# A change to a kernel

A Trainium2 kernel in raw Bass. Each change is traced through the code before it is run; then its result is given, and at the end why.

## The inputs

From the reference program:

~~~python
kernel_name = 'mk_gnn_resnorm_d2_gnn_r8_9c3471'
~~~

The reference program's inputs, by name, type and shape:

~~~text
x: float32 [6250, 256]
src: int32 [100000]
dst: int32 [100000]
edge_attr_64: float32 [100000, 64]
L0_gnn_eps: float32 []
L0_gnn_ee_w1: float32 [64, 256]
L0_gnn_ee_b1: float32 [256]
L0_gnn_ee_w2: float32 [256, 256]
L0_gnn_ee_b2: float32 [256]
L0_gnn_w1: float32 [256, 1024]
L0_gnn_b1: float32 [1024]
L0_gnn_g1: float32 [1024]
L0_gnn_be1: float32 [1024]
L0_gnn_w2: float32 [1024, 1024]
L0_gnn_b2: float32 [1024]
L0_gnn_g2: float32 [1024]
L0_gnn_be2: float32 [1024]
L0_gnn_w3: float32 [1024, 256]
L0_gnn_b3: float32 [256]
L0_gnn_bn_g: float32 [256]
L0_gnn_bn_b: float32 [256]
L1_gnn_W: float32 [256, 256]
L1_gnn_att: float32 [4, 128]
~~~

## The kernel

This version passes the check below. Parts that the changes do not touch are left out, as marked.

~~~python
from contextlib import ExitStack
import concourse.bass as bass
from concourse import mybir
ALU = mybir.AluOpType
ACT = mybir.ActivationFunctionType
AX = mybir.AxisListType
F32 = mybir.dt.float32
I32 = mybir.dt.int32
BF16 = mybir.dt.bfloat16
F32R = mybir.dt.float32r
P = 128
N_NODES, N_EDGES = 6250, 100000
D, EDIM, EMB, H = 256, 64, 256, 1024
HEADS, C = 4, 64
NODE_TILES = -(-N_NODES // P)
EDGE_TILES = -(-N_EDGES // P)
BATCH = 7
UNIT = 2
AHEAD = 4
GROUP = 6
PAD_TILES = 2 * AHEAD * GROUP
ALL_TILES = EDGE_TILES + PAD_TILES
B_HIGH, B_LOW = 64, 96
TILE_ROWS = -(-EDGE_TILES // P)
GROW = C + 1
PARTS = 3
TABLE = HEADS * GROW + HEADS * PARTS // 2
BIG = 2.0 ** 100
BANKS = 3
DIV_GROUP = float(65536 // GROUP + 1)
FAR = 1000.0
LN_EPS = 1e-5
SLOPE = 0.2
DEN_EPS = 1e-16
MANY = 1 << 20
COUNT_ROW = {UNIT: 1, GROUP: 3}
class Chain:
    def __init__(self, eng, sem):
        self.eng, self.sem, self.base, self.count = eng, sem, None, 0
    def note(self, ins):
        self.count += 1
        ins.then_inc(self.sem, 1)
        return self.count
    def reach(self, count):
        self.eng.wait_ge(self.sem, count if self.base is None else self.base + count)
    def step(self, ins):
        self.reach(self.note(ins))
    def enter(self):
        self.reg = self.eng.alloc_register(f"{self.sem.name}_count")
        self.eng.reg_mov(self.reg, self.count)
        self.before = self.count
    def begin(self):
        self.base, self.count = self.eng.snap(self.reg, min_val=0, max_val=MANY * 64), 0
    def end(self):
        self.eng.reg_add(self.reg, self.reg, self.count)
    def leave(self, trips):
        self.count, self.base = self.before + trips * self.count, None
class Walk:
    def __init__(self, eng, plan, name, size=UNIT):
        self.eng, self.plan, self.size = eng, plan, size
        self.row = COUNT_ROW[size]
        self.tile = eng.alloc_register(f"{name}_tile")
        self.node = eng.alloc_register(f"{name}_node")
        self.left = eng.alloc_register(f"{name}_left")
        eng.reg_mov(self.node, 0)
        eng.reg_load(self.tile, plan[0:1, 0, 0:1])
        eng.reg_load(self.left, plan[0:1, self.row, 0:1])
    def place(self):
        return (self.eng.snap(self.tile, min_val=0, max_val=ALL_TILES - self.size),
                self.eng.snap(self.node, min_val=0, max_val=NODE_TILES))
    def advance(self):
        eng = self.eng
        eng.reg_add(self.tile, self.tile, self.size)
        eng.reg_add(self.left, self.left, -1)
        with eng.If_eq(self.left, 0):
            eng.reg_add(self.node, self.node, 1)
            node = eng.snap(self.node, min_val=0, max_val=NODE_TILES)
            eng.reg_load(self.tile, self.plan[0:1, 0, bass.ds(node, 1)])
            eng.reg_load(self.left, self.plan[0:1, self.row, bass.ds(node, 1)])
class Rounds:
    def __init__(self, eng, plan, name, size=UNIT):
        self.eng, self.name, self.size = eng, name, size
        self.reg = eng.alloc_register(f"{name}_round")
        eng.reg_mov(self.reg, 1)
        self.trips = eng.value_load(plan[0:1, COUNT_ROW[size] + 1, 0:1], min_val=1, max_val=MANY)
        self.now = [1, 2, 3]
    def begin(self):
        n = self.eng.snap(self.reg, min_val=1, max_val=MANY)
        self.now = [n, self.eng.snap(n + 1), self.eng.snap(n + 2)]
    def end(self):
        self.eng.reg_add(self.reg, self.reg, 1)
    def seen(self, sems, at, k=None):
        sem = sems[at % AHEAD] if k is None else sems[self.size * (at % AHEAD) + k]
        self.eng.wait_ge(sem, self.now[1 + at // AHEAD])
    def landed(self, sems, at, k=None):
        sem = sems[at % AHEAD] if k is None else sems[self.size * (at % AHEAD) + k]
        self.eng.wait_ge(sem, self.now[at // AHEAD] * 16)
def bass_gnn_resnorm(nc, x, srcT, dstT, dst_rows, eaT, eps, ee_w1, ee_b1, ee_w2, ee_b2, w1, b1, g1T,
                     be1T, w2, b2, g2T, be2T, w3, b3, bn_g, bn_b, gat_wT, att_src, att_dst, out):
    with ExitStack() as ctx:
        def sb(name, shape, dt=F32):
            return ctx.enter_context(nc.sbuf_tensor(name, shape, dt))
        in_phase = []
        def phase_sem(name):
            in_phase.append(nc.alloc_semaphore(name))
            return in_phase[-1]
        def end_phase():
            nc.clear_and_free_semaphores(in_phase)
            nc.all_engine_barrier()
            in_phase.clear()
        table = nc.dram_tensor("wh_table", (NODE_TILES * P, TABLE), F32, kind="Internal").ap()
        x1_dram = nc.dram_tensor("x1_rows", (NODE_TILES * P, D), F32, kind="Internal").ap()
# ... lines 113 to 136 left out
        score_dst = sb("score_dst", [P, NODE_TILES + 1, HEADS])
        z_max = sb("z_max", [P, NODE_TILES + 1, HEADS])
        SUM0 = D + EMB + 1
        sums = sb("sums", [P, (NODE_TILES + 1) * SUM0])
        sum0 = sums[:, :].rearrange("p (b f) -> p b f", f=SUM0)
        SUM1 = HEADS * GROW
        sum1 = sums[:, 0:(NODE_TILES + 1) * SUM1].rearrange("p (b f) -> p b f", f=SUM1)
        SPARE = (NODE_TILES + 1) * SUM1
        ARENA = 7000
        def phase_arena(own, columns=ARENA):
            arenas.append(f"arena{len(arenas)}")
            return own.enter_context(nc.sbuf_tensor(arenas[-1], [P, columns], F32))
        arenas = []
        def take(tensor, at, shape):
            n = 1
            for s in shape:
                n *= s
            v = tensor[:, at[0]:at[0] + n]
            at[0] += n
            if len(shape) == 2:
                return v.rearrange("p (a b) -> p a b", b=shape[1])
            if len(shape) == 3:
                return v.rearrange("p (a b c) -> p a b c", b=shape[1], c=shape[2])
            return v
        first = ExitStack()
        arena = phase_arena(first)
        at_raw = [ARENA - 2 * EMB]
        ee_w1_raw, ee_b1_raw = take(arena, at_raw, [EMB]), take(arena, at_raw, [EMB])
        with ExitStack() as own:
            at = [0]
            dst_f = take(arena, at, [TILE_ROWS, P])
            dst_neg = take(arena, at, [TILE_ROWS, P])
            hi, lo = take(arena, at, [TILE_ROWS]), take(arena, at, [TILE_ROWS])
            tile_no, tile_back = take(arena, at, [TILE_ROWS]), take(arena, at, [TILE_ROWS])
            base_lo, base_hi = take(arena, at, [NODE_TILES]), take(arena, at, [NODE_TILES])
            above, meets = take(arena, at, [NODE_TILES]), take(arena, at, [NODE_TILES])
            ranges, ranges_all = take(arena, at, [2, NODE_TILES]), take(arena, at, [2, NODE_TILES])
            firsts, counts = take(arena, at, [NODE_TILES]), take(arena, at, [NODE_TILES])
            total, wanted = take(arena, at, [1]), take(arena, at, [NODE_TILES])
            counts_i = own.enter_context(nc.sbuf_tensor("counts_i", [1, NODE_TILES + 1], I32))
            rows_i = sums[:, ALL_TILES:ALL_TILES + TILE_ROWS * P].bitcast(I32).rearrange("p (c e) -> p c e", e=P)
            cols_i = sums[:, 0:ALL_TILES].bitcast(I32)
            plan_in, loaded, weights_in = phase_sem("plan_in"), phase_sem("loaded"), phase_sem("weights_in")
            made = phase_sem("made")
            ranged = phase_sem("ranged")
            reduced = phase_sem("reduced")
            own_steps, pool_steps = phase_sem("plan_steps"), phase_sem("const_steps")
            iota_made = phase_sem("iota_made")
            POOL_ZEROS = ALL_TILES + TILE_ROWS * P
            ACT_ZEROS = sums.shape[1] - (sums.shape[1] - POOL_ZEROS) // 2 // P * P
            block = own.enter_context(nc.Block())
            @block.scalar
            def _(act):
                act.wait_ge(iota_made, 1)
                to = sums[:, ACT_ZEROS:].rearrange("p (n e) -> p n e", e=P)
                nc.scalar.activation(to, iota_row[:, :].rearrange("p (o e) -> p o e", o=1).to_broadcast(
                    [P, to.shape[1], P]), ACT.Copy, scale=0.0)
            def every_partition(row, n):
                return row.rearrange("(o n) -> o n", o=1).to_broadcast([P, n])
            @block.sync
            def _(sp):
# ... lines 198 to 207 left out
                for to, of in [(ee_w2s, ee_w2), (w1s, w1), (w2s, w2), (w3s, w3), (gat_w, gat_wT)]:
                    sp.dma_start(to[:, :, :], of.rearrange("(k p) n -> p k n", p=P)).then_inc(weights_in, 16)
                for to, of in [(g1s, g1T), (be1s, be1T), (g2s, g2T), (be2s, be2T)]:
                    sp.dma_start(to[:, :], of).then_inc(weights_in, 16)
                for to, of in [(b1_all, b1), (b2_all, b2), (ee_b2_all, ee_b2), (b3_all, b3),
                               (bn_g_all, bn_g), (bn_b_all, bn_b), (att_s, att_src), (att_d, att_dst)]:
                    sp.dma_start(to[:, :], every_partition(of, to.shape[1])).then_inc(weights_in, 16)
            @block.gpsimd
            def _(pool):
# ... lines 217 to 227 left out
                for n, c in enumerate((LN_EPS, -0.5, -1.0, 0.0)):
                    g.memset(powers[:, n:n + 1], c)
                g.memset(ident[:, :], 0.0).then_inc(pool_steps, 1)
                pool.wait_ge(pool_steps, 1)
                g.affine_select(out=ident[:, :], in_=ident[:, :], compare_op=ALU.not_equal, fill=1.0, base=0,
                                pattern=[[-1, P]], channel_multiplier=1)
                g.memset(sums[:, POOL_ZEROS:ACT_ZEROS], 0.0)
                pool.wait_ge(ranged, 1)
                g.partition_all_reduce(ranges_all, ranges, P, bass.bass_isa.ReduceOp.max).then_inc(reduced, 1)
            @block.vector
            def _(dve):
# ... lines 239 to 252 left out
                for c in range(TILE_ROWS):
# ... lines 254 to 257 left out
                    chain.step(v.scalar_tensor_tensor(ranges[:, 1, :], meets, tile_no[:, c:c + 1],
                                                      ranges[:, 1, :], ALU.mult, ALU.max))
                v.tensor_copy(total[0:1, :], total_zero(v, chain, total)).then_inc(ranged, 1)
                dve.wait_ge(reduced, 1)
                r = ranges_all[0:1, :, :]
                chain.step(v.tensor_scalar(firsts[0:1, :], r[:, 0, :], -1.0, FAR, ALU.mult, ALU.add))
                v.tensor_scalar(plan[0:1, 0, 0:NODE_TILES], firsts[0:1, :], float(EDGE_TILES), None, ALU.min)
                chain.step(v.scalar_tensor_tensor(counts[0:1, :], r[:, 0, :], -FAR, r[:, 1, :], ALU.add, ALU.add))
                v.memset(plan[0:1, 0, NODE_TILES:], EDGE_TILES)
                for size, times, shift in ((UNIT, 1.0, 1), (GROUP, DIV_GROUP, 16)):
                    row = COUNT_ROW[size]
                    chain.step(v.tensor_scalar(wanted[0:1, :], counts[0:1, :], 1.0, float(size - 1), ALU.max,
                                               ALU.add))
                    chain.step(v.tensor_scalar(counts_i[0:1, 0:NODE_TILES], wanted[0:1, :], times, None, ALU.mult))
                    chain.step(v.tensor_scalar(plan[0:1, row, 0:NODE_TILES], counts_i[0:1, 0:NODE_TILES], shift,
                                               None, ALU.logical_shift_right))
                    v.memset(plan[0:1, row, NODE_TILES:], MANY)
                    chain.step(v.tensor_reduce(total[0:1, :], plan[0:1, row, 0:NODE_TILES], AX.X, ALU.add))
                    chain.step(v.tensor_scalar(counts_i[0:1, 0:1], total[0:1, :], float(AHEAD - 1), None, ALU.add))
                    chain.step(v.tensor_scalar(plan[0:1, row + 1, 0:1], counts_i[0:1, 0:1], 2, None,
                                               ALU.logical_shift_right))
                v.memset(sums[:, 0:POOL_ZEROS], 0.0)
        with ExitStack() as own:
            split_steps = phase_sem("split_steps")
            block = own.enter_context(nc.Block())
            @block.vector
            def _(dve):
                v, chain = nc.vector, Chain(dve, split_steps)
                v.memset(ee_whb[EDIM:, :].bitcast(F32), 0.0)
                v.tensor_copy(ee_whb[0:EDIM, :], ee_w1_raw[0:EDIM, :])
                chain.step(v.tensor_copy(ee_whl[:, :], ee_w1_raw))
                v.tensor_tensor(ee_whl[EDIM:, :], ee_w1_raw[EDIM:, :], ee_whl[EDIM:, :].bitcast(F32), ALU.subtract)
                high, low = slice(B_HIGH, B_HIGH + 1), slice(B_LOW, B_LOW + 1)
                v.tensor_copy(ee_whb[high, :], ee_b1_raw[high, :])
                chain.step(v.tensor_copy(ee_whb[low, :], ee_b1_raw[low, :]))
                v.tensor_tensor(ee_whb[low, :], ee_b1_raw[low, :], ee_whb[low, :].bitcast(F32), ALU.subtract)
                v.tensor_scalar(self_row[:, 0:EMB], self_row[:, 0:EMB], 0.0, None, ALU.max)
                v.memset(self_row[:, EMB:], 1.0)
                v.tensor_scalar(eps2[:, :], eps2[:, :], 2.0, None, ALU.add)
                v.tensor_copy(ident_bf[:, :], ident[:, :])
        first.close()
        with ExitStack() as own:
            arena, at = phase_arena(own, ARENA - 2 * 2 * UNIT * P), [0]
            xg = take(arena, at, [AHEAD * UNIT, D])
            hid = take(arena, at, [2, UNIT, (EMB + 2)])
            ea = take(arena, at, [AHEAD, UNIT * P])
            ea_high, ea_low = [own.enter_context(nc.sbuf_tensor(name, [P, 2, UNIT * P], F32R))
                               for name in ("ea_high", "ea_low")]
            hits = take(arena, at, [AHEAD, UNIT, P])
            rel = take(arena, at, [2, UNIT])
            idx = [own.enter_context(nc.sbuf_tensor(f"idx{u}", [P, UNIT], I32)) for u in range(AHEAD)]
            ps_hid = [own.enter_context(nc.psum_tensor(f"ps_hid{i}", [P, UNIT, EMB], F32)) for i in range(2)]
            ps_sum = [own.enter_context(nc.psum_tensor(f"ps_sum{i}", [P, 2, 512], F32)) for i in range(2)]
            def many(name, n=AHEAD):
                return [phase_sem(f"{name}{i}") for i in range(n)]
            ea_in, xg_in = [many("ea_in"), many("ea_in_again")], many("xg_in", AHEAD * UNIT)
            high_set, low_set = many("high_set"), many("low_set")
            rel_set, hits_set = many("rel_set"), many("hits_set")
            hid_mm, hid_set, sum_mm, sum_out = many("hid_mm"), many("hid_set"), many("sum_mm"), many("sum_out")
            ones_set = phase_sem("ones_set")
            idx_set = many("idx_set")
            block = own.enter_context(nc.Block())
            @block.sync
            def _(sp):
                rounds, walk = Rounds(sp, plan, "ea"), Walk(sp, plan, "ea")
                def load(p):
                    tile, _ = walk.place()
                    rounds.seen(low_set, p - AHEAD)
                    for q in range(2):
                        sp.dma_start(ea[q * EDIM:(q + 1) * EDIM, p % AHEAD, :],
                                     eaT[:, bass.ds(tile * P, UNIT * P)]).then_inc(ea_in[q][p % AHEAD], 16)
                    walk.advance()
                load(0)
# ... lines 331 to 338 left out
            def _(pool):
# ... lines 340 to 343 left out
                def index(p):
                    tile, _ = walk.place()
                    rounds.seen(sum_mm, p - AHEAD)
                    g.tensor_copy(idx[p % AHEAD][:, :], src_cols[:, bass.ds(tile, UNIT)]).then_inc(
                        idx_set[p % AHEAD], 1)
                def gather(p):
                    rounds.seen(idx_set, p)
                    walk.advance()
                    for k in range(UNIT):
                        g.indirect_dma_start(xg[:, UNIT * (p % AHEAD) + k, :], None, x,
                                             bass.IndirectOffsetOnAxis(ap=idx[p % AHEAD][:, k:k + 1], axis=0)
                                             ).then_inc(xg_in[UNIT * (p % AHEAD) + k], 16)
# ... lines 356 to 372 left out
                def high(p):
                    for q in range(2):
                        rounds.landed(ea_in[q], p)
                    rounds.seen(hid_mm, p - 2)
                    rounds.seen(low_set, p - 2)
                    nc.scalar.activation(ea_high[:, p % 2, :], ea[:, p % AHEAD, :], ACT.Copy).then_inc(
                        high_set[p % AHEAD], 1)
                def relu(p):
                    rounds.seen(hid_mm, p)
                    rounds.seen(sum_mm, p - 2)
                    nc.scalar.activation(hid[:, p % 2, :, 0:EMB], ps_hid[p % 2][:, :, :],
                                         ACT.Relu).then_inc(hid_set[p % AHEAD], 1)
# ... lines 385 to 398 left out
                def hidden(p):
                    rounds.seen(high_set, p)
                    rounds.seen(low_set, p)
                    rounds.seen(hid_set, p - 2)
                    for k in range(UNIT):
                        tile = slice(k * P, (k + 1) * P)
                        nc.tensor.matmul(ps_hid[p % 2][:, k, :], ea_high[:, p % 2, tile], ee_whl[:, :],
                                         start=True, stop=False)
                        mm = nc.tensor.matmul(ps_hid[p % 2][:, k, :], ea_low[:, p % 2, tile], ee_whb[:, :],
                                              start=False, stop=True)
                    mm.then_inc(hid_mm[p % AHEAD], 1)
# ... lines 410 to 427 left out
            def _(dve):
# ... lines 429 to 435 left out
                before = dve.alloc_register("node_before")
                def low(p):
                    rounds.seen(high_set, p)
                    rounds.seen(hid_mm, p - 2)
                    v.tensor_tensor(ea_low[0:EDIM, p % 2, :], ea[0:EDIM, p % AHEAD, :],
                                    ea_high[0:EDIM, p % 2, :].bitcast(F32), ALU.subtract).then_inc(
                                        low_set[p % AHEAD], 1)
                def compare(p):
                    rounds.seen(hits_set, p - 2)
                    tile, node = walk.place()
                    v.tensor_tensor(rel[:, p % 2, :], dst_cols[:, bass.ds(tile, UNIT)],
                                    node_base[:, bass.ds(node, 1)].to_broadcast([P, UNIT]),
                                    ALU.subtract).then_inc(rel_set[p % AHEAD], 1)
                    node_before = dve.snap(before, min_val=0, max_val=NODE_TILES)
                    dve.reg_mov(before, walk.node)
                    rounds.seen(rel_set, p)
                    rounds.seen(sum_mm, p - AHEAD)
                    for k in range(UNIT):
                        ins = v.tensor_scalar(hits[:, p % AHEAD, k, :], iota_row[:, :], rel[:, p % 2, k:k + 1],
                                              None, ALU.is_equal)
                    ins.then_inc(hits_set[p % AHEAD], 1)
                    walk.advance()
                    return node_before
                dve.reg_mov(before, 0)
                low(0)
                low(1)
                compare(0)
                with dve.Fori(0, rounds.trips):
                    rounds.begin()
                    for u in range(AHEAD):
                        node = compare(u + 1)
                        low(u + 2)
                        rounds.seen(sum_mm, u)
                        rounds.seen(sum_out, u - 1)
                        to = sum0[:, bass.ds(node, 1), :].rearrange("p a f -> p (a f)")
                        v.tensor_tensor(to[:, 0:D + EMB].rearrange("p (a f) -> p a f", a=2),
                                        to[:, 0:D + EMB].rearrange("p (a f) -> p a f", a=2),
                                        ps_sum[u % 2][:, :, 0:EMB], ALU.add)
                        v.tensor_tensor(to[:, D + EMB:], to[:, D + EMB:], ps_sum[u % 2][:, 1, EMB:EMB + 1],
                                        ALU.add).then_inc(sum_out[u], 1)
                    rounds.end()
        end_phase()
        node_mlp(nc, locals())
        end_phase()
        attention(nc, locals())
        end_phase()
        output_norm(nc, locals())
def total_zero(v, chain, total):
    chain.step(v.memset(total[0:1, :], 0.0))
    return total[0:1, :]
def norm_factors(g, chain, mv, powers):
    mean, var, scale, shift = [mv[:, :, c:c + 1].rearrange("p n o -> p (n o)") for c in range(4)]
    eps, root, minus = [powers[:, c:c + 1].to_broadcast([P, mv.shape[1]]) for c in range(3)]
    chain.step(g.tensor_tensor(scale, var, eps, ALU.add))
    g.tensor_tensor(shift, mean, minus, ALU.mult)
    chain.step(g.tensor_tensor(scale, scale, root, ALU.pow))
    return g.tensor_tensor(shift, shift, scale, ALU.mult)
def node_mlp(nc, env):
    e, phase_sem = env, env["phase_sem"]
    take, sum0 = e["take"], e["sum0"]
    KH, KD = H // P, D // P
    STEPS = 5
    with ExitStack() as own:
        def sem(name):
            return phase_sem(name)
        def ps(name, shape):
            return own.enter_context(nc.psum_tensor(name, shape, F32))
        arena, at = e["phase_arena"](own), [0]
        edge_sum = take(arena, at, [EMB + 1])
        edge_sumT = take(arena, at, [KD, P])
        xa, xc = take(arena, at, [D]), take(arena, at, [D])
        h0, hT = take(arena, at, [D]), take(arena, at, [KD, P])
        a1, a2 = take(arena, at, [H]), take(arena, at, [H])
        a1T, a2T = take(arena, at, [KH, P]), take(arena, at, [KH, P])
        y, x1, x1T = take(arena, at, [D]), take(arena, at, [D]), take(arena, at, [KD, P])
        wh_row = take(arena, at, [TABLE])
        wh = wh_row[:, 0:HEADS * GROW].rearrange("p (h c) -> p h c", h=HEADS)
        wh_scores = wh[:, :, C:GROW].rearrange("p h c -> p (h c)")
        wh_parts = wh_row[:, HEADS * GROW:].bitcast(BF16)
        rest = take(arena, at, [HEADS])
        prod = take(arena, at, [D])
        st1, st2 = take(arena, at, [2, 6]), take(arena, at, [2, 6])
        mv1, mv2, mvx = take(arena, at, [4]), take(arena, at, [4]), take(arena, at, [4])
        ps_e = ps("ps_e", [P, 2, D])
        ps_x = ps("ps_x", [P, 2, D])
        ps_1 = ps("ps_1", [P, 2, 512])
        ps_2 = ps("ps_2", [P, 2, 512])
        ps_n = ps("ps_n", [P, KH, P])
        (xa_in, xc_in, edge_set, edge_t, edge_c, e_mm, h_set, h_t, h_c, a1_mm, a1_out, a1_set, a1_n,
         a1_t, a1_c, a2_mm, a2_out, a2_set, a2_n, a2_t, a2_c, y_mm, x1_set, x1_t, x1_c, wh_mm, wh_set,
         x1_stored, wh_stored, xc_used, h0_used, steps, a1_var, a2_var, y_var, y_set, x1_var, x1_fac,
         parts_set, pool_steps) = [sem(f"s_{n}") for n in (
            "xa_in xc_in edge_set edge_t edge_c e_mm h_set h_t h_c a1_mm a1_out a1_set a1_n a1_t a1_c "
            "a2_mm a2_out a2_set a2_n a2_t a2_c y_mm x1_set x1_t x1_c wh_mm wh_set x1_stored "
            "wh_stored xc_used h0_used dve_steps a1_var a2_var y_var y_set x1_var x1_fac parts_set pool_steps").split()]
        def pipeline(eng, body, chain=None, last=NODE_TILES):
            for i in range(STEPS - 1):
                body(i)
            if chain:
                chain.enter()
            with eng.Fori(STEPS - 1, last) as i:
                i = eng.snap(i, min_val=STEPS - 1, max_val=last - 1)
                if chain:
                    chain.begin()
                body(i)
                if chain:
                    chain.end()
            if chain:
                chain.leave(last - STEPS + 1)
            for i in range(last, NODE_TILES + STEPS - 1):
                body(i)
        def runs(i, lag):
            return not isinstance(i, int) or 0 <= i - lag < NODE_TILES
        def past(i, n=0):
            return not isinstance(i, int) or i - n > 0
        def rows(dram, i):
            return dram[bass.ds(i * P, P), :]
        block = own.enter_context(nc.Block())
        @block.sync
        def _(sp):
            def body(i):
# ... lines 557 to 569 left out
                if runs(i, 4):
                    t = i - 4
                    sp.wait_ge(parts_set, t + 1)
                    sp.dma_start(rows(e["table"], t), wh_row).then_inc(wh_stored, 16)
            pipeline(sp, body)
# ... lines 575 to 577 left out
        def _(pool):
            g, chain = nc.gpsimd, Chain(pool, pool_steps)
            def edges(i):
                if past(i):
                    pool.wait_ge(edge_t, i)
                    pool.wait_ge(h0_used, i)
                g.tensor_tensor(edge_sum, sum0[:, bass.ds(i, 1), D:].rearrange("p a f -> p (a f)"),
                                e["self_row"][:, :], ALU.add).then_inc(edge_set, 1)
            def factors(t, aggregated, mv, done):
                pool.wait_ge(aggregated, t + 1)
                norm_factors(g, chain, mv.rearrange("p (n c) -> p n c", n=1), e["powers"]).then_inc(done, 1)
            def parts(t):
                no_change = e["powers"][:, 3:4].to_broadcast([P, HEADS])
                pool.wait_ge(wh_set, t + 1)
                chain.step(g.tensor_tensor(wh_parts[:, 0:HEADS], wh_scores, no_change, ALU.add))
                chain.step(g.tensor_tensor(rest, wh_scores, wh_parts[:, 0:HEADS], ALU.subtract))
                chain.step(g.tensor_tensor(wh_parts[:, HEADS:2 * HEADS], rest, no_change, ALU.add))
                g.tensor_tensor(wh_parts[:, 2 * HEADS:], rest, wh_parts[:, HEADS:2 * HEADS],
                                ALU.subtract).then_inc(parts_set, 1)
            def body(i):
                if runs(i, 3):
# ... lines 599 to 612 left out
        def _(pe):
            t_ = nc.tensor
            ident = e["ident"]
            def turn(to, of, n):
                for k in range(n):
                    mm = t_.transpose(to[:, k * P:(k + 1) * P], of[:, k * P:(k + 1) * P], ident[:, :])
                return mm
            def product(to, rowsT, weights, n):
                for k in range(n):
                    mm = t_.matmul(to, rowsT[:, k, :], weights[:, k, :], start=(k == 0), stop=(k == n - 1))
                return mm
            def half(n):
                return slice(n * 512, (n + 1) * 512)
# ... lines 626 to 681 left out
        def _(act):
            a = nc.scalar
            def scaled(to, scale, shift):
                for k in range(KH):
                    ins = a.activation(to[:, k, :], ps_n[:, k, :], ACT.Relu, bias=shift[:, k:k + 1],
                                       scale=scale[:, k:k + 1])
                return ins
            def copied(to, of):
                return a.activation(to.rearrange("p k n -> p (k n)"), of, ACT.Copy)
            def normed(x, mv):
                return a.activation(x, x, ACT.Identity, bias=mv[:, 3:4], scale=mv[:, 2:3])
            def body(i):
# ... lines 694 to 704 left out
                if runs(i, 3):
                    act.wait_ge(a2_set, i - 2)
                    normed(a2, mv2).then_inc(a2_n, 1)
                if runs(i, 4):
                    t = i - 4
# ... lines 710 to 719 left out
                if runs(i, 1):
                    act.wait_ge(a1_set, i)
                    normed(a1, mv1).then_inc(a1_n, 1)
                if runs(i, 0):
                    act.wait_ge(h_t, i + 1)
# ... lines 725 to 729 left out
        def _(dve):
            v, chain = nc.vector, Chain(dve, steps)
            def wide(t, first, mm, of, bias, a, st, mv, turned, read, aggregated):
                dve.wait_ge(mm, t + 1)
                if not first:
                    dve.wait_ge(turned, t)
                ins = v.tensor_tensor(a.rearrange("p (n f) -> p n f", n=2), of[:, :, :],
                                      bias.rearrange("p (n f) -> p n f", n=2), ALU.add)
                ins.then_inc(read, 1)
                dve.wait_ge(read, t + 1)
                for n in range(2):
# ... lines 741 to 744 left out
            def narrow(x, aggregated):
                chain.step(v.bn_stats(st1x, x))
                v.memset(idle, 0.0)
                v.bn_aggr(mvx[:, 0:2], st1x).then_inc(aggregated, 1)
            st1x, idle = take(arena, at, [6]), take(arena, at, [1])
            def body(i):
# ... lines 751 to 761 left out
                if runs(i, 4):
# ... lines 763 to 766 left out
                    chain.step(v.tensor_tensor(y, y, e["bn_b_all"][:, :], ALU.add))
                    v.scalar_tensor_tensor(y, y, 0.0, xc, ALU.max, ALU.add).then_inc(xc_used, 1)
                    dve.wait_ge(xc_used, t + 1)
                    narrow(y, x1_var)
                if runs(i, 0):
# ... lines 772 to 778 left out
                    v.scalar_tensor_tensor(h0, e["ee_b2_all"][:, :], edge_sum[:, EMB:EMB + 1], h0,
                                           ALU.mult, ALU.add).then_inc(h0_used, 1)
                if runs(i, 4):
                    t = i - 4
                    dve.wait_ge(x1_fac, t + 1)
                    if past(i, 4):
                        dve.wait_ge(x1_t, t)
                        dve.wait_ge(x1_stored, t * 16)
                    v.tensor_scalar(x1, y, mvx[:, 2:3], mvx[:, 3:4], ALU.mult, ALU.add).then_inc(x1_set, 1)
                if runs(i, 0):
                    dve.wait_ge(h0_used, i + 1)
# ... lines 790 to 804 left out
def attention(nc, env):
    e, phase_sem = env, env["phase_sem"]
    take, sums, sum1, plan = e["take"], e["sums"], e["sum1"], e["plan"]
    src_cols, dst_cols, ident = e["src_cols"], e["dst_cols"], e["ident"]
    with ExitStack() as own:
        def many(name, n=AHEAD):
            return [phase_sem(f"{name}{i}") for i in range(n)]
        def ps(name, shape, dt=F32):
            return own.enter_context(nc.psum_tensor(name, shape, dt))
        at = [e["SPARE"]]
        rows = take(sums, at, [AHEAD * GROUP * TABLE])
        rows_by_slot = rows.rearrange("p (t c) -> p t c", c=TABLE)
        whg = rows_by_slot[:, :, 0:HEADS * GROW].rearrange("p t (h c) -> p t h c", h=HEADS)
        parts = rows.bitcast(BF16).rearrange("p (t c) -> p t c", c=2 * TABLE)[:, :, 2 * HEADS * GROW:]
        hits = take(sums, at, [AHEAD * GROUP, P])
        hitsT = take(sums, at, [2 * GROUP, P])
        assert at[0] <= sums.shape[1]
        arena, at = e["phase_arena"](own), [0]
        miss = take(arena, at, [GROUP * P]).bitcast(BF16).rearrange("p (g n) -> p g n", n=P)
        rel = take(arena, at, [AHEAD, GROUP])
        ones = take(arena, at, [GROUP * HEADS * P // 2]).bitcast(BF16).rearrange("p (g n) -> p g n", n=P)
        minus_big = take(arena, at, [P // 2]).bitcast(BF16)
        flat = take(arena, at, [P]).bitcast(BF16).rearrange("p (g n) -> p g n", n=P)
        partsT = take(arena, at, [P]).bitcast(BF16).rearrange("p (g n) -> p g n", n=P)
        where = take(arena, at, [GROUP, HEADS])
        idle = take(arena, at, [1])
        tile_top = take(arena, at, [GROUP, HEADS])
        top, zt = take(arena, at, [HEADS]), take(arena, at, [HEADS])
        node_z = take(arena, at, [2, 2 * HEADS])
        fall, shrink = take(arena, at, [2, HEADS]), take(arena, at, [2, HEADS])
        ze, zp = take(arena, at, [GROUP, HEADS]), take(arena, at, [2 * GROUP, HEADS])
        idx = [own.enter_context(nc.sbuf_tensor(f"gidx{u}", [P, GROUP], I32)) for u in range(AHEAD)]
        ps_top = [ps(f"ps_top{i}", [P, HEADS, P]) for i in range(BANKS)]
        ps_parts = ps("ps_parts", [P, P], BF16)
        ps_miss = ps("ps_miss", [P, GROUP, P], BF16)
        ps_node = ps("ps_node", [P, GROUP, 2 * HEADS])
        ps_sum = [ps(f"ps_att{i}", [P, HEADS, GROW]) for i in range(2)]
        whg_in = many("whg_in", AHEAD * GROUP)
        top_mm, top_read = many("g_topmm", AHEAD * GROUP), many("g_topread", AHEAD * GROUP)
        (rel_set, idx_set, miss_set, hits_set, turned, parts_turned, flat_set, partsT_set, hitsT_set, node_set,
         fall_set, shrink_set, node_mm, zp_set, p_set, half_weighed, weighed, half_mm, att_mm, att_out) = [many(n) for n in (
            "g_rel g_idx g_miss g_hits g_turned g_pturned g_flat g_partsT g_hitsT g_node g_fall g_shrink "
            "g_nodemm g_zp g_p g_hweighed g_weighed g_halfmm g_attmm g_attout").split()]
        ident_bf = e["ident_bf"]
        ones_set = phase_sem("g_ones")
        HALF = GROUP // 2
        PART_ROWS = GROUP * PARTS * HEADS
        steps = phase_sem("g_steps")
        block = own.enter_context(nc.Block())
        def slot(p, n=AHEAD):
            return slice(GROUP * (p % n), GROUP * (p % n) + GROUP)
        @block.gpsimd
        def _(pool):
            g = nc.gpsimd
            for s in rel_set + idx_set:
                pool.sem_inc(s, 1)
            rounds, walk = Rounds(pool, plan, "whg", GROUP), Walk(pool, plan, "whg", GROUP)
            def prepare(p):
                u = p % AHEAD
                rounds.seen(miss_set, p - AHEAD)
                rounds.seen(half_mm, p - AHEAD)
                tile, node = walk.place()
                g.tensor_copy(idx[u][:, :], src_cols[:, bass.ds(tile, GROUP)]).then_inc(idx_set[u], 1)
                g.tensor_tensor(rel[:, u, :], dst_cols[:, bass.ds(tile, GROUP)],
                                e["node_base"][:, bass.ds(node, 1)].to_broadcast([P, GROUP]),
                                ALU.subtract).then_inc(rel_set[u], 1)
                rounds.seen(idx_set, p)
                walk.advance()
                for k in range(GROUP):
                    if k == HALF:
                        rounds.seen(att_mm, p - AHEAD)
                        g.tensor_tensor(idle, e["powers"][:, 0:1], e["powers"][:, 0:1], ALU.add)
                    g.indirect_dma_start(rows_by_slot[:, GROUP * u + k, :], None,
                                         e["table"], bass.IndirectOffsetOnAxis(ap=idx[u][:, k:k + 1], axis=0)
                                         ).then_inc(whg_in[GROUP * u + k], 16)
            for p in range(AHEAD):
# ... lines 881 to 889 left out
        def _(act):
# ... lines 891 to 894 left out
            def hit(p):
                s = p % AHEAD
                rounds.seen(miss_set, p)
                rounds.seen(att_mm, p - AHEAD)
                a.activation(hits[:, slot(p), :], miss[:, slot(p, 2), :], ACT.Copy, bias=1.0,
                             scale=-1.0).then_inc(hits_set[s], 1)
                rounds.seen(turned, p)
                rounds.seen(node_mm, p - 2)
                a.activation(hitsT[:, slot(p, 2), :], ps_miss[:, :, :], ACT.Copy, bias=1.0,
                             scale=-1.0).then_inc(hitsT_set[s], 1)
            def flatten(p):
                for k in range(GROUP):
                    rounds.landed(whg_in, p, k)
                rounds.seen(parts_turned, p - 2)
                a.activation(flat[:, p % 2, 0:PART_ROWS].rearrange("p (k c) -> p k c", k=GROUP),
                             parts[:, slot(p), :], ACT.Copy).then_inc(flat_set[p % AHEAD], 1)
            def turned_parts(p):
                rounds.seen(parts_turned, p)
                rounds.seen(top_mm, p - 2, GROUP - 1)
                a.activation(partsT[0:PART_ROWS, p % 2, :], ps_parts[0:PART_ROWS, :], ACT.Copy).then_inc(
                    partsT_set[p % AHEAD], 1)
            def shrinks(p):
                rounds.seen(fall_set, p)
                rounds.seen(att_out, p - 2)
                a.activation(shrink[:, p % 2, :], fall[:, p % 2, :], ACT.Exp).then_inc(shrink_set[p % AHEAD], 1)
            def weights(p):
                rounds.seen(zp_set, p)
                a.activation(whg[:, slot(p), :, C:GROW].rearrange("p k h c -> p k (h c)"),
                             zp[:, slot(p, 2), :], ACT.Exp).then_inc(p_set[p % AHEAD], 1)
            def weigh(p, first, behind):
                if p < 0:
                    return
                if first == 0:
                    rounds.seen(p_set, p)
                for k in range(first, behind):
# ... lines 930 to 932 left out
                    if k == HALF - 1:
                        ins.then_inc(half_weighed[p % AHEAD], 1)
                    if k == GROUP - 1:
                        ins.then_inc(weighed[p % AHEAD], 1)
            def part(p):
                if p >= 1:
                    weights(p - 1)
                    shrinks(p - 1)
                weigh(p - 1, 0, HALF)
                flatten(p + 1)
                weigh(p - 1, HALF, GROUP - 1)
                turned_parts(p + 1)
                weigh(p - 1, GROUP - 1, GROUP)
                hit(p + 1)
# ... lines 947 to 957 left out
        def _(pe):
# ... lines 959 to 962 left out
            def nodes(p):
                rounds.seen(node_set, p)
                rounds.seen(hitsT_set, p)
                rounds.seen(zp_set, p - 1)
                for k in range(GROUP):
                    mm = t.matmul(ps_node[:, k, :], hitsT[:, GROUP * (p % 2) + k, :], node_z[:, p % 2, :],
                                  start=True, stop=True)
                mm.then_inc(node_mm[p % AHEAD], 1)
            def turn_misses(p):
                rounds.seen(miss_set, p)
                rounds.seen(hitsT_set, p - 1)
                for k in range(GROUP):
                    mm = t.transpose(ps_miss[:, k, :], miss[:, GROUP * (p % 2) + k, :], ident_bf[:, :])
                mm.then_inc(turned[p % AHEAD], 1)
            def turn_parts(p):
                rounds.seen(flat_set, p)
                rounds.seen(partsT_set, p - 1)
                t.transpose(ps_parts[0:PART_ROWS, :], flat[:, p % 2, 0:PART_ROWS], ident_bf[:, :]).then_inc(
                    parts_turned[p % AHEAD], 1)
            def spread(p, k):
                if k == 0:
                    rounds.seen(partsT_set, p)
                    rounds.seen(miss_set, p)
                rounds.seen(top_read, p if k >= BANKS else p - 1, (k - BANKS) % GROUP)
                to = ps_top[k % BANKS]
                t.matmul(to[:, :, :], miss[:, GROUP * (p % 2) + k, :], minus_big.rearrange(
                    "p (o n) -> p o n", o=1).to_broadcast([P, HEADS, P]), start=True, stop=False)
                for h in range(HEADS):
                    mm = t.matmul(to[:, h, :], ones[0:PART_ROWS, HEADS * k + h, :], partsT[0:PART_ROWS, p % 2, :],
                                  start=False, stop=(h == HEADS - 1))
                mm.then_inc(top_mm[GROUP * (p % AHEAD) + k], 1)
            def add_up(p, k):
# ... lines 995 to 1005 left out
                if k == GROUP - 1:
                    mm.then_inc(att_mm[p % AHEAD], 1)
            def part(p):
                if p >= 1:
                    nodes(p - 1)
                for k in range(GROUP):
                    spread(p, k)
                    if p >= 2 and BANKS - 1 <= k < GROUP - 1:
                        add_up(p - 2, HALF + k - BANKS + 1)
                turn_misses(p + 1)
                turn_parts(p + 1)
                if p >= 1:
                    for k in range(HALF):
                        add_up(p - 1, k)
# ... lines 1020 to 1030 left out
        def _(dve):
# ... lines 1032 to 1046 left out
            iota_row = e["iota_row"]
            def state(tensor, node):
                return tensor[:, bass.ds(node, 1), :].rearrange("p a h -> p (a h)")
            def misses(p):
                rounds.seen(rel_set, p)
                rounds.seen(turned, p - 2)
                rounds.seen(hits_set, p - 2)
                rounds.seen(top_mm, p - 2, GROUP - 1)
                v.tensor_tensor(miss[:, slot(p, 2), :],
                                iota_row[:, :].rearrange("p (o n) -> p o n", o=1).to_broadcast([P, GROUP, P]),
                                rel[:, p % AHEAD, :].rearrange("p (g o) -> p g o", o=1).to_broadcast([P, GROUP, P]),
                                ALU.not_equal).then_inc(miss_set[p % AHEAD], 1)
            def tops(p):
                q, s = p % 2, p % AHEAD
                for k in range(GROUP):
                    rounds.seen(top_mm, p, k)
                    v.tensor_reduce(tile_top[:, k, :], ps_top[k % BANKS][:, :, :], AX.X, ALU.max).then_inc(
                        top_read[GROUP * s + k], 1)
                _, node = walk.place()
                dve.reg_mov(nodes[2], nodes[1])
                dve.reg_mov(nodes[1], nodes[0])
                dve.reg_mov(nodes[0], walk.node)
                to_sum = dve.snap(nodes[2], min_val=0, max_val=NODE_TILES)
                walk.advance()
                score, z = state(e["score_dst"], node), state(e["z_max"], node)
                rounds.seen(node_mm, p - 2)
                v.tensor_tensor(node_z[:, q, HEADS:], score, score, ALU.max)
                rounds.seen(top_read, p, GROUP - 1)
                chain.step(v.tensor_reduce(top, tile_top.rearrange("p k h -> p h k"), AX.X, ALU.max))
                chain.step(v.tensor_tensor(top, top, score, ALU.add))
                chain.step(v.scalar_tensor_tensor(zt, top, SLOPE, top, ALU.mult, ALU.max))
                v.tensor_tensor(node_z[:, q, 0:HEADS], z, zt, ALU.max).then_inc(node_set[s], 1)
                rounds.seen(node_set, p)
                rounds.seen(shrink_set, p - 2)
                v.tensor_tensor(fall[:, q, :], z, node_z[:, q, 0:HEADS], ALU.subtract).then_inc(fall_set[s], 1)
                rounds.seen(fall_set, p)
                chain.step(v.tensor_tensor(z, z, node_z[:, q, 0:HEADS], ALU.max))
                return to_sum
            def exponents(p):
                rounds.seen(node_mm, p)
                chain.step(v.tensor_tensor(ze, whg[:, slot(p), :, C:GROW].rearrange("p k h c -> p k (h c)"),
                                           ps_node[:, :, HEADS:], ALU.add))
                chain.step(v.scalar_tensor_tensor(ze, ze, SLOPE, ze, ALU.mult, ALU.max))
                chain.step(v.tensor_tensor(ze, ze, ps_node[:, :, 0:HEADS], ALU.subtract))
                rounds.seen(p_set, p - 2)
                v.tensor_scalar(zp[:, slot(p, 2), :], ze, 0.0, None, ALU.min).then_inc(zp_set[p % AHEAD], 1)
            def accumulate(p, node):
                rounds.seen(att_mm, p)
                rounds.seen(shrink_set, p)
                rounds.seen(att_out, p - 1)
                to = sum1[:, bass.ds(node, 1), :].rearrange("p a (h c) -> p (a h) c", h=HEADS)
                for h in range(HEADS):
                    ins = v.scalar_tensor_tensor(to[:, h, :], to[:, h, :], shrink[:, p % 2, h:h + 1],
                                                 ps_sum[p % 2][:, h, :], ALU.mult, ALU.add)
                ins.then_inc(att_out[p % AHEAD], 1)
            def part(p):
                if p >= 1:
                    exponents(p - 1)
                node = tops(p)
                misses(p + 2)
                if p >= 2:
                    accumulate(p - 2, node)
            misses(0)
            misses(1)
            part(0)
            part(1)
            chain.enter()
            with dve.Fori(0, rounds.trips):
                rounds.begin()
                chain.begin()
                for u in range(AHEAD):
                    part(u + 2)
                chain.end()
                rounds.end()
def output_norm(nc, env):
    e, phase_sem, take, sum1 = env, env["phase_sem"], env["take"], env["sum1"]
    with ExitStack() as own:
        def sem(name):
            return phase_sem(name)
        arena, at = e["phase_arena"](own), [0]
        den, st = take(arena, at, [BATCH * HEADS]), take(arena, at, [BATCH, 6])
        mv = take(arena, at, [2, BATCH, 4])
        wide = [e["SPARE"]]
        x1, res = take(e["sums"], wide, [2, BATCH, D]), take(e["sums"], wide, [2, BATCH, D])
        low, high = take(e["sums"], wide, [BATCH * D]), take(e["sums"], wide, [BATCH * D])
        idle = take(arena, at, [1])
        x1_in = [sem("x1_in0"), sem("x1_in1")]
        stored = [sem("stored0"), sem("stored1")]
        low_set, exp_set, var_set, res_set, normed, steps, pool_steps = [
            sem(f"f_{n}") for n in "low exp var res normed steps pool_steps".split()]
        out, x1_dram = e["out"], e["x1_dram"]
        BATCHES = NODE_TILES // BATCH
        PAIRS = -(-BATCHES // 2)
        block = own.enter_context(nc.Block())
        def batch(dram, i):
            return dram[bass.ds(i * BATCH * P, BATCH * P), :].rearrange("(t p) d -> p t d", p=P)
        @block.sync
        def _(sp):
            def load(i, q):
                sp.dma_start(x1[:, q, :, :], batch(x1_dram, i)).then_inc(x1_in[q], 16)
            def store(i, q):
                sp.wait_ge(normed, i + 1)
                sp.dma_start(batch(out, i), res[:, q, :, :]).then_inc(stored[q], 16)
            load(0, 0)
            load(1, 1)
            with sp.Fori(0, BATCHES // 2 - 1) as j:
                j = sp.snap(j, min_val=0, max_val=BATCHES // 2 - 2)
                for q in range(2):
                    store(2 * j + q, q)
                    load(2 * j + 2 + q, q)
            store(BATCHES - 3, 0)
            load(BATCHES - 1, 0)
            store(BATCHES - 2, 1)
            store(BATCHES - 1, 0)
            sp.wait_ge(stored[0], 16 * PAIRS)
            sp.wait_ge(stored[1], 16 * (BATCHES - PAIRS))
        def halves(eng, body, chain=None):
            for q in range(2):
# ... lines 1165 to 1179 left out
        def _(pool):
            g, chain = nc.gpsimd, Chain(pool, pool_steps)
            def body(i, q, j):
                pool.wait_ge(var_set, i + 1)
                norm_factors(g, chain, mv[:, q, :, :], e["powers"]).then_inc(res_set, 1)
            halves(pool, body, chain)
        @block.scalar
        def _(act):
            def body(i, q, j):
                act.wait_ge(low_set, i + 1)
                nc.scalar.activation(low, low, ACT.Exp).then_inc(exp_set, 1)
                act.wait_ge(res_set, i + 1)
                for n in range(BATCH):
                    ins = nc.scalar.activation(res[:, q, n, :], res[:, q, n, :], ACT.Identity,
                                               bias=mv[:, q, n, 3:4], scale=mv[:, q, n, 2:3])
                ins.then_inc(normed, 1)
            halves(act, body)
        @block.vector
        def _(dve):
            v, chain = nc.vector, Chain(dve, steps)
            def body(i, q, j):
# ... lines 1201 to 1204 left out
                chain.step(v.tensor_tensor(high.rearrange("p (h c) -> p h c", c=C), s[:, :, 0:C],
                                           den.rearrange("p (h c) -> p h c", c=1).to_broadcast(
                                               [P, BATCH * HEADS, C]), ALU.mult))
                v.tensor_scalar(low, high, 0.0, None, ALU.min).then_inc(low_set, 1)
                dve.wait_ge(x1_in[q], (j + 1) * 16)
                if not isinstance(i, int) or i >= 2:
                    dve.wait_ge(stored[q], j * 16)
                row = res[:, q, :, :].rearrange("p t d -> p (t d)")
                chain.step(v.scalar_tensor_tensor(row, high, 0.0, x1[:, q, :, :].rearrange("p t d -> p (t d)"),
# ... lines 1214 to 1220 left out
                for n in range(BATCH):
                    ins = v.bn_aggr(mv[:, q, n, 0:2], st[:, n, :])
                ins.then_inc(var_set, 1)
            halves(dve, body, chain)
def kernel(**inputs):
# ... lines 1226 to 1230 left out
    def padded(v, n, fill):
        out = np.full((n, *v.shape[1:]), fill, v.dtype)
        out[:len(v)] = v
        return out
# ... lines 1235 to 1253 left out
    for name, v in arrays.items():
        v = np.ascontiguousarray(v)
        fed[f"in_{name}"] = v
        args.append(nc.dram_tensor(f"in_{name}", v.shape, mybir.dt.from_np(v.dtype), kind="ExternalInput").ap())
    out = nc.dram_tensor("out_rows", (NODE_TILES * P, D), F32, kind="ExternalOutput").ap()
# ... lines 1259 to 1262 left out
~~~

## The check

Each version is built for the chip and then run in the instruction-level simulator with its race detector on. The run must end, and the outputs must be finite and agree with the reference within bounds. A version can fail by a data race, a semaphore race, a deadlock, NaN or inf, wrong values, a read of memory that it has not written, or a refusal by the build. The simulator fills memory that was never written with NaN and refuses most reads of bytes that still belong to an earlier tile. The race detector takes semaphore waits and drains, with what follows from them, as order. Queue order serves between TensorE's matmuls and transposes, except in the row-tile case below; on another engine it does not order a compute instruction's write after an earlier compute instruction's read, whatever the distance. It also counts as data races, when nothing orders them, two engines on one PSUM bank and 32-partition quadrant, reads included; two matmuls from different row tiles of one tiling mode into one bank and quadrant; and two Pool instructions in which different Q7 cores both read or both write the same 16 partitions, the cores being counted from each operand's start partition. A wait on an engine's compute instruction covers its earlier compute instructions. Most reads of SBUF or PSUM bytes last written under another tensor's name are refused, padding included.

## Change 1, to the kernel above

~~~diff
--- before.py
+++ after.py
@@ -1076,36 +1076,48 @@
                 chain.step(v.tensor_tensor(top, top, score, ALU.add))
                 chain.step(v.scalar_tensor_tensor(zt, top, SLOPE, top, ALU.mult, ALU.max))
                 v.tensor_tensor(node_z[:, q, 0:HEADS], z, zt, ALU.max).then_inc(node_set[s], 1)
+                return to_sum, z
+            def falls(p, z):
+                q, s = p % 2, p % AHEAD
                 rounds.seen(node_set, p)
                 rounds.seen(shrink_set, p - 2)
                 v.tensor_tensor(fall[:, q, :], z, node_z[:, q, 0:HEADS], ALU.subtract).then_inc(fall_set[s], 1)
+            def keep_top(p, z):
                 rounds.seen(fall_set, p)
-                chain.step(v.tensor_tensor(z, z, node_z[:, q, 0:HEADS], ALU.max))
-                return to_sum
-            def exponents(p):
+                chain.step(v.tensor_tensor(z, z, node_z[:, p % 2, 0:HEADS], ALU.max))
+            def exponents(p, node):
                 rounds.seen(node_mm, p)
-                chain.step(v.tensor_tensor(ze, whg[:, slot(p), :, C:GROW].rearrange("p k h c -> p k (h c)"),
-                                           ps_node[:, :, HEADS:], ALU.add))
-                chain.step(v.scalar_tensor_tensor(ze, ze, SLOPE, ze, ALU.mult, ALU.max))
-                chain.step(v.tensor_tensor(ze, ze, ps_node[:, :, 0:HEADS], ALU.subtract))
+                step = chain.note(v.tensor_tensor(ze, whg[:, slot(p), :, C:GROW].rearrange("p k h c -> p k (h c)"),
+                                                  ps_node[:, :, HEADS:], ALU.add))
+                accumulate(p - 2, node, 0)
+                chain.reach(step)
+                step = chain.note(v.scalar_tensor_tensor(ze, ze, SLOPE, ze, ALU.mult, ALU.max))
+                accumulate(p - 2, node, 1)
+                chain.reach(step)
+                step = chain.note(v.tensor_tensor(ze, ze, ps_node[:, :, 0:HEADS], ALU.subtract))
+                accumulate(p - 2, node, 2)
+                chain.reach(step)
                 rounds.seen(p_set, p - 2)
                 v.tensor_scalar(zp[:, slot(p, 2), :], ze, 0.0, None, ALU.min).then_inc(zp_set[p % AHEAD], 1)
-            def accumulate(p, node):
-                rounds.seen(att_mm, p)
-                rounds.seen(shrink_set, p)
-                rounds.seen(att_out, p - 1)
-                to = sum1[:, bass.ds(node, 1), :].rearrange("p a (h c) -> p (a h) c", h=HEADS)
-                for h in range(HEADS):
-                    ins = v.scalar_tensor_tensor(to[:, h, :], to[:, h, :], shrink[:, p % 2, h:h + 1],
-                                                 ps_sum[p % 2][:, h, :], ALU.mult, ALU.add)
-                ins.then_inc(att_out[p % AHEAD], 1)
+                accumulate(p - 2, node, 3)
+            def accumulate(p, node, h):
+                if p < 0:
+                    return
+                if h == 0:
+                    rounds.seen(att_mm, p)
+                    rounds.seen(shrink_set, p)
+                    rounds.seen(att_out, p - 1)
+                to = sum1[:, bass.ds(node, 1), h * GROW:(h + 1) * GROW].rearrange("p a c -> p (a c)")
+                ins = v.scalar_tensor_tensor(to, to, shrink[:, p % 2, h:h + 1], ps_sum[p % 2][:, h, :],
+                                             ALU.mult, ALU.add)
+                if h == HEADS - 1:
+                    ins.then_inc(att_out[p % AHEAD], 1)
             def part(p):
-                if p >= 1:
-                    exponents(p - 1)
-                node = tops(p)
+                node, z = tops(p)
                 misses(p + 2)
-                if p >= 2:
-                    accumulate(p - 2, node)
+                falls(p, z)
+                keep_top(p, z)
+                exponents(p, node)
             misses(0)
             misses(1)
             part(0)
~~~

### Trace

1. The diff is one hunk, all in the vector block of `attention`.
 - `tops` now ends at the `node_z` write and returns `to_sum, z`.
 - `falls(p, z)` takes the `fall` write, with its waits on `node_set` and `shrink_set`.
 - `keep_top(p, z)` takes the `z` update, behind `fall_set`.
 - `exponents(p, node)` keeps its three `ze` instructions, using `chain.note`/`chain.reach`, and places `accumulate(p - 2, node, 0..3)` among them.
 - `accumulate` handles one head, guarded by `p < 0`, and raises `att_out` on the last head.
 - `part(p)` becomes tops(p), misses(p+2), falls(p), keep_top(p), exponents(p). Formerly it was exponents(p-1), tops(p), misses(p+2), accumulate(p-2).
 No tile, bank or semaphore is added. The tensor, scalar and Pool blocks are unchanged.

2. `falls` and `keep_top`. `z` is a view at a `snap` taken before `walk.advance()`, so a later register update does not move it. `rounds.seen(node_set, p)` orders the read of `node_z`. `rounds.seen(fall_set, p)` orders the `z` write after `fall` has read `z`, and also after the earlier `tops` read of `z`. The old `fall[:, q, :]` contents are read by `shrinks(p-2)`, and `rounds.seen(shrink_set, p - 2)` holds the overwrite. No gap there.

3. `ze` in `exponents`. Step one writes `ze`, head 0 is issued, then `chain.reach(step)` waits for that count before step two. The same holds for steps two and three, so the Trainium skill's Vector page, which says a same-engine read after write needs a semaphore, is respected. Is `ze` rewritten in the next part while the `zp` instruction still reads it? Between them, `tops(p+1)` issues `chain.step(v.tensor_reduce(top, ...))` and waits on it; that later Vector wait covers the earlier read. Ordered.

4. `accumulate` by head. The slice `h * GROW:(h + 1) * GROW` is 65 columns, equal to the former `to[:, h, :]`; `ps_sum[p % 2][:, h, :]` also has 65. Head 0 waits `att_mm(p)`, `shrink_set(p)` and `att_out(p-1)`; heads 1 to 3 follow on the same queue. `att_out` is raised by head 3, which covers the earlier heads. `node` for `accumulate(p-2)` is `to_sum` of `tops(p)`, as formerly. Each operand set has one PSUM tensor. Values agree.

5. `ps_node`. Its writer is `nodes(p)`, holding `rounds.seen(zp_set, p - 1)`. Both Vector reads of `ps_node` precede the `zp` instruction, and `exponents(p)` waits `node_mm(p)` first. So the bank is handed over correctly for any p where `nodes(p)` runs.

6. Middle trip, p = 10. Does waiting for `node_mm(10)` inside part(10) form a cycle? On the tensor engine, `part(p)` calls `nodes(p - 1)`, so `nodes(10)` opens its part(11). It must first end part(10):
 - spread(10,k) is released by `top_read`, raised in `tops(10)`.
 - add_up(8, 3..5) lies in part(10); its waits are left out.
 - turn_misses(11) needs `miss_set(11)`, from `misses(11)` in Vector part(9), and `hitsT_set(10)`.
 - turn_parts(11) needs `flat_set(11)`, from ScalarE part(10), whose `weights(9)` needs `zp_set(9)`, now given in Vector part(9). `shrinks(9)` needs `fall_set(9)` and `att_out(7)`, both from Vector part(9).
 - add_up(9, 0..2) uses bank 1, last read by accumulate(7), which ended in Vector part(9).
 Then `nodes(10)` needs `node_set(10)` from `tops(10)`, `hitsT_set(10)` and `zp_set(9)`. All precede the wait, so the printed lines show no cycle mid-run. `accumulate(8)` needs `att_mm(8)`, from tensor part(10), also before.

7. First trips. part(0): `exponents(0)` waits `node_mm(0)`, `nodes(0)` runs at tensor part(1). `accumulate(-2, ...)` returns. `rounds.seen(p_set, -2)` uses `now[0]` = 1, the primed count. part(1): `exponents(1)` waits `node_mm(1)`, from tensor part(2). This means that the Vector prologue now waits for a tensor part inside the tensor loop, which opens with `nodes(1)`; what tensor part(1) needs from Vector is issued before that wait. It passes.

8. Last trip. Call the trip count T. Vector parts run 0 and 1, then `part(u + 2)` for u = 0..3 in each trip, so the last is p = 4T+1. Formerly the last `exponents` was exponents(4T), needing `nodes(4T)` from tensor part(4T+1). Now `exponents(4T+1)` is issued and waits on `node_mm(4T+1)`. That needs a `nodes(4T+1)`, which by `if p >= 1: nodes(p - 1)` belongs to tensor part(4T+2).

9. Does tensor part(4T+2) exist? The tensor driver loop is left out (lines 1020 to 1030). It can be bounded by printed lines: part(4T+2) calls `spread(4T+2, 3)`, which waits `rounds.seen(top_read, p, 0)`, that is `top_read` of 4T+2. Only `tops(4T+2)` raises that, and Vector stops at 4T+1. So a tensor part(4T+2) would never finish, and the earlier version, which passes, cannot contain it. The tensor parts must reach 4T+1, since `tops(4T+1)` needs `spread(4T+1, k)`. They therefore end exactly there, with last `nodes(4T)`.

10. In numbers: take T = 2. `now` in the last trip is [2, 3, 4]; u = 3 gives p = 5 in local terms (9 globally), slot 1, `now[2]` = 4. Counting `node_mm[1]`: priming 1 (implied by the `now[0]` = 1 convention), then `nodes(1)` and `nodes(5)` make 3. `nodes(9)` would give 4 and is not issued by any printed caller. The Vector queue waits for 4 and stays at 3. Only a separate trailing `nodes` call among the hidden lines would avoid this, and the earlier version had no consumer for such a result.

11. Other consequences of the extra tail: `zp_set(4T+1)` would have no printed reader, and accumulate(4T-1) heads 0 to 3 come after the `node_mm(4T+1)` wait, so the last accumulation is also blocked. The block never ends, and `end_phase()` is not reached.

12. Weighing. The steady state is correctly ordered: `falls`, `keep_top`, the `ze` chain and per-head `accumulate` all close, so no race is met earlier. The shift from exponents(p-1) to exponents(p) adds one call at the end, while the tensor side still lags `nodes` by one part. On every schedule the final Vector part is forecast to wait for ever on `node_mm[1]`: a hang. The residual doubt is the unseen tensor driver loop.

Verdict before the run: it deadlocks (chance of passing: 8 in 100).

### Result

The version deadlocked.

~~~text
DeadlockException: Deadlock detected!
simulate(): machine quiescent with 6 timeline(s) still parked — deadlock:
  The program has branches, so an instruction said to be still to come may never run.
  Core 0: DVE is stuck at I-4655 (TensorTensor, kernel.py:1090): g_nodemm1 (Sem221) is 41 and must be >= 42. Everything found on this core that adds to it has run; PE I-3679 (Matmult, kernel.py:968) is the last in program order.
  Core 0: PL is stuck at I-4717 (EventSemaphore, just before kernel.py:108): barrier_Pool_Activation_PE_DVE_SP_gather (Sem96) is 3 and must be >= 4. DVE I-4712 (Drain) would add 1, but comes 20 instructions after I-4655, where DVE is stuck; 8 more instructions would add to it.
  Core 0: ACT is stuck at I-4709 (EventSemaphore): barrier_Pool_Activation_PE_DVE_SP_release (Sem97) is 0 and must be >= 1. PL I-4718 (EventSemaphore, just before kernel.py:108) would add 4, but comes 1 instruction after I-4717, where PL is stuck; 2 more instructions would add to it.
  Core 0: PE is stuck at I-4711 (EventSemaphore): barrier_Pool_Activation_PE_DVE_SP_release (Sem97) is 0 and must be >= 1. PL I-4718 (EventSemaphore, just before kernel.py:108) would add 4, but comes 1 instruction after I-4717, where PL is stuck; 2 more instructions would add to it.
  Core 0: SP is stuck at I-4715 (EventSemaphore): barrier_Pool_Activation_PE_DVE_SP_release (Sem97) is 0 and must be >= 1. PL I-4718 (EventSemaphore, just before kernel.py:108) would add 4, but comes 1 instruction after I-4717, where PL is stuck; 2 more instructions would add to it.
~~~

## Trying a fix

Steps 8 to 10 found it: DVE waits at the first `ze` instruction for `g_nodemm1` >= 42, but it stays at 41, since the last Vector part asks for one `nodes` call more than PE makes. The repair must restore `exponents(p - 1)` while keeping `accumulate` two parts behind.

~~~diff
--- before.py
+++ after.py
@@ -1090,15 +1090,15 @@
                 step = chain.note(v.tensor_tensor(ze, whg[:, slot(p), :, C:GROW].rearrange("p k h c -> p k (h c)"),
                                                   ps_node[:, :, HEADS:], ALU.add))
-                accumulate(p - 2, node, 0)
+                accumulate(p - 1, node, 0)
                 chain.reach(step)
                 step = chain.note(v.scalar_tensor_tensor(ze, ze, SLOPE, ze, ALU.mult, ALU.max))
-                accumulate(p - 2, node, 1)
+                accumulate(p - 1, node, 1)
                 chain.reach(step)
                 step = chain.note(v.tensor_tensor(ze, ze, ps_node[:, :, 0:HEADS], ALU.subtract))
-                accumulate(p - 2, node, 2)
+                accumulate(p - 1, node, 2)
                 chain.reach(step)
                 rounds.seen(p_set, p - 2)
                 v.tensor_scalar(zp[:, slot(p, 2), :], ze, 0.0, None, ALU.min).then_inc(zp_set[p % AHEAD], 1)
-                accumulate(p - 2, node, 3)
+                accumulate(p - 1, node, 3)
             def accumulate(p, node, h):
                 if p < 0:
@@ -1118,5 +1118,6 @@
                 falls(p, z)
                 keep_top(p, z)
-                exponents(p, node)
+                if p >= 1:
+                    exponents(p - 1, node)
             misses(0)
             misses(1)
~~~

The last wait becomes `node_mm` of 4T, which PE raises in part 4T+1. Heads still belong to part p-2, matching `to_sum`. The new risk is that `zp_set(p - 1)` follows `tops(p)` and head 2 of `accumulate(p - 2)`; these need `weigh(p - 2)` and `shrinks(p - 2)` from ScalarE part p-1, which need only `zp_set(p - 2)`. No cycle shows in printed lines; left-out waits in `add_up` remain the doubt. Chance of passing: 90 in 100.

The patched version passed the check.

The run confirms that the hang is gone and no race replaces it; it says nothing of a chip, where the patched version was not run. It is a cure: no wait is added, and head-by-head `accumulate` stays. Given up is `exponents` at lag 0. The try's "must restore" is too strict: step 10 names a trailing `nodes` call on the tensor engine, which would also supply the missing increment; that was not tried. The forecast's "which need only `zp_set(p - 2)`" is false: `shrinks(p - 2)` also waits for `fall_set` of p-2 and `att_out` of p-4, and the later tiles of `weigh(p - 2)` are queued behind `flatten(p)` and, for the last one, `turned_parts(p)`, which have waits of their own.

## Why change 1 failed

The deciding rule is in the code: a wait needs an increment for every index that it asks for, the last one included. Before the change the lag protected these lines: `part(p)` called `exponents(p - 1)`, and the tensor part of the same number calls `nodes(p - 1)`. A chip would hang too: the Trainium skill's page on debugging hangs lists unsatisfiable semaphore waits as a cause.

The trace in hindsight. The forecast was right. Steps 8 and 9 decided it, and they hold. Step 6 is loose where it has `tops(10)` release every `spread(10, k)`: for k below `BANKS` the wait is for `top_read` of 9, raised in `tops(9)`.

Step 9 bounded the left-out tensor driver by printed lines, and step 10 left open a trailing `nodes` call. The message closes that doubt: everything found that adds to the semaphore has run, and PE stands at the barrier. The priming increment was taken from the `now[0]` convention; the message shows a count one short, which fits that convention but does not print the priming.

Step 6 left out the waits of `add_up`; the stop at the last part shows no earlier cycle. The trace named no second fault, and the passing run of the patched version shows none behind the first.

To carry over. When a change moves a consumer from lag p-1 to p in a software pipeline, run the last trip by hand on both engines and check that the producer's loop still issues the increment for the last index waited on.
